# A change to a kernel

A Trainium2 kernel in raw Bass. Each change is traced through the code before it is run; then its result is given, and at the end why.

## The inputs

From the reference program:

~~~python
kernel_name = 'mk_sandwich_d1_jaxref_r8_afa092'
_drawn_inputs = setup_inputs
def setup_inputs(seed: int=0):
    np.random.seed(seed)
    _w = jnp.asarray
    def _L0_attn_setup():
        import jax, jax.numpy as jnp
        import numpy as np
        B, S, E, H = (4, 512, 128, 16)
        D = E // H
        def _phi(x):
            return jax.nn.elu(x) + 1.0
        key = jax.random.key(seed)
        k1, k2, k3 = jax.random.split(key, 3)
        x = jax.random.normal(k1, (B, S, E), dtype=jnp.float32)
        W_qkv = jax.random.normal(k2, (E, 3 * E), dtype=jnp.float32) * E ** (-0.5)
        b_qkv = jnp.zeros((3 * E,), dtype=jnp.float32)
        W_proj = jax.random.normal(k3, (E, E), dtype=jnp.float32) * E ** (-0.5)
        b_proj = jnp.zeros((E,), dtype=jnp.float32)
        return {'x': x, 'W_qkv': W_qkv, 'b_qkv': b_qkv, 'W_proj': W_proj, 'b_proj': b_proj}
    _L0_attn_in = _L0_attn_setup()
    def _L0_ffn_setup():
        import jax, jax.numpy as jnp
        import numpy as np
        EPS = 1e-05
        LN_EPS = 1e-05
        NUM_EXPERTS = 8
        TOP_K = 2
        HIDDEN = 128
        INTER = 256
        def _swiglu(x, wg, wu, wd):
            return jax.nn.silu(x @ wg) * (x @ wu) @ wd
        key = jax.random.key(seed)
        ks = jax.random.split(key, 10)
        B, S, H, I, E = (8, 512, HIDDEN, INTER, NUM_EXPERTS)
        std_h = 1.0 / np.sqrt(H)
        std_i = 1.0 / np.sqrt(I)
        return {'x': jax.random.normal(ks[0], (B, S, H), dtype=jnp.float32), 'ln_scale': jnp.ones((H,), dtype=jnp.float32), 'ln_bias': jnp.zeros((H,), dtype=jnp.float32), 'gate_w': jax.random.normal(ks[1], (E, H), dtype=jnp.float32) * 0.01, 'Wg': jax.random.normal(ks[2], (E, H, I), dtype=jnp.float32) * std_h, 'Wu': jax.random.normal(ks[3], (E, H, I), dtype=jnp.float32) * std_h, 'Wd': jax.random.normal(ks[4], (E, I, H), dtype=jnp.float32) * std_i, 'sWg': jax.random.normal(ks[5], (H, I), dtype=jnp.float32) * std_h, 'sWu': jax.random.normal(ks[6], (H, I), dtype=jnp.float32) * std_h, 'sWd': jax.random.normal(ks[7], (I, H), dtype=jnp.float32) * std_i}
    _L0_ffn_in = _L0_ffn_setup()
    _d = {'L0_attn_x': _L0_attn_in['x'], 'L0_attn_W_qkv': _L0_attn_in['W_qkv'], 'L0_attn_b_qkv': _L0_attn_in['b_qkv'], 'L0_attn_W_proj': _L0_attn_in['W_proj'], 'L0_attn_b_proj': _L0_attn_in['b_proj'], 'L0_ffn_ln_scale': _L0_ffn_in['ln_scale'], 'L0_ffn_ln_bias': _L0_ffn_in['ln_bias'], 'L0_ffn_gate_w': _L0_ffn_in['gate_w'], 'L0_ffn_Wg': _L0_ffn_in['Wg'], 'L0_ffn_Wu': _L0_ffn_in['Wu'], 'L0_ffn_Wd': _L0_ffn_in['Wd'], 'L0_ffn_sWg': _L0_ffn_in['sWg'], 'L0_ffn_sWu': _L0_ffn_in['sWu'], 'L0_ffn_sWd': _L0_ffn_in['sWd']}
    _x0 = _d['L0_attn_x']
    _d['L0_attn_x'] = jax.random.normal(jax.random.fold_in(jax.random.key(seed), 1), (8, 1024, 128), dtype=_x0.dtype)
    del _x0
    return _d
def setup_inputs(seed=0):
    import zlib
    import numpy as np
    out = dict(_drawn_inputs(seed))
    spreads = {'L0_attn_b_qkv': (0.0, 0.1),
     'L0_attn_b_proj': (0.0, 0.1),
     'L0_ffn_ln_scale': (1.0, 0.2),
     'L0_ffn_ln_bias': (0.0, 0.1)}
    factors = {}
    for name, (base, spread) in spreads.items():
        noise = np.random.default_rng([zlib.crc32(name.encode()), seed]).standard_normal(out[name].shape)
        drawn = base * np.exp(spread * noise) if base else spread * noise
        out[name] = jnp.asarray(drawn.astype(out[name].dtype))
    for name, factor in factors.items():
        out[name] = (out[name] * factor).astype(out[name].dtype)
    return out
~~~

## The kernel

This version passes the check below. Parts that the changes do not touch are left out, as marked.

~~~python
import concourse.bass as bass
from concourse import mybir
from contextlib import ExitStack
import math
P = 128
E = 128
B, S = 8, 1024
NT = S // P
HEADS, D = 16, 8
INTER = 256
IC = INTER // P
NE = 8
TOK = B * S
W = 2 * P
# ... lines 15 to 19 left out
TILES = 2
WSLOTS = 4
XDEEP = 4
# ... lines 23 to 27 left out
QU = 8
GROUPS = UNITS // QU
HALF = QU // 2
HALVES = UNITS // HALF
YB = 4
FIRST = 5
WINDOW = 2
N1 = 32
N2 = UNITS - N1
J1 = N1 // QU
# ... lines 38 to 50 left out
ROUTER_AT = tuple(range(43, 59))
PRODUCTS_AT = (40, 47, 58, 66)
# ... lines 53 to 56 left out
LATE = 2
STRAND = 6
SPLIT_STEP = 41
SEVENTH = B - 2
RANKS_OF = {5: SEVENTH, 21: B - 1}
T_AT = (14, 16)
LOGITS_AT = 18
COUNT_AT = 24
X_AHEAD = 3
SLOTS7_FROM = 5
MAIN_FROM = 5
ROUTER_FROM = 18
WEIGHTS_FROM = 21
SLOTS_FROM = 22
TABLE_FROM = 24
U_AFTER = 12
UT_AFTER = (14, 16)
EXP_AFTER = {4: SEVENTH, 20: B - 1}
# ... lines 75 to 81 stand in the diff
C_NORM_FROM = {0: 62, 1: 67}
C_NORM_STEP = 2
PACK_AT = 5
XNT_AT = 6
Q_AT = 6
XN_TILES = {1: range(0, 4), 2: range(4, 6), 4: range(6, 8)}
EXP_AT = 5
KEEP = 2 * NT * E + NT
def program(nc, x, w_qkv, b_qkv, w_proj, b_proj, ln_scale, ln_bias, gate_w, wg, wu, wd, swg, swu, swd, out):
    f32, f32r, bf16, i32 = mybir.dt.float32, mybir.dt.float32r, mybir.dt.bfloat16, mybir.dt.int32
    ALU, ACT, AX = mybir.AluOpType, mybir.ActivationFunctionType, mybir.AxisListType
    ds = bass.ds
    x_v = x.rearrange("b (p t) f -> b p (t f)", t=NT)
    out_v = out.rearrange("b (p t) f -> b p (t f)", t=NT)
    wgu_dram = nc.dram_tensor("wgu_dram", (NE, P, 2 * INTER), f32, kind="Internal").ap()
    slots_dram = nc.dram_tensor("slots_dram", (SLOTS, ROW), f32, kind="Internal").ap()
    routed_dram = nc.dram_tensor("routed_dram", (2 * TOK + PADS, E), f32, kind="Internal").ap()
    routed_v = routed_dram[0:2 * TOK, :].rearrange("(b p t) f -> b p (t f)", b=B, p=P)
    ctx = ExitStack()
    with ctx:
# ... lines 102 to 105 left out
        def sem(name):
            return ctx.enter_context(nc.semaphore(name))
# ... lines 108 to 112 left out
        ident = sb("ident", [P, P])
        ones = sb("ones", [P, P])
        ones_bf = sb("ones_bf", [P, 512], bf16)
# ... lines 116 to 136 left out
        pad_rows = sb("pad_rows", [P, TILES * NE, ROW])
# ... lines 138 to 142 left out
        spare_rows = keep[:, 4:6, :].rearrange("p b n -> p (b n)")[:, 0:TILES * NE * ROW].rearrange("p (e n) -> p e n", n=ROW)
# ... lines 144 to 174 left out
        total_bf = sb("total_bf", [P, NE], bf16)
# ... lines 176 to 188 left out
        xb = [xn, v1]
# ... lines 190 to 195 left out
        cnt = sb("cnt", [P, NE])
# ... lines 197 to 204 left out
        through = sb("through", [P, 1 + NE])
# ... lines 206 to 230 left out
        st_c = sb("st_c", [P, 2 * NT, 6])
        r_c = sb("r_c", [P, 2, 2 * NT])
        bank_t = [pb("bank_t0"), pb("bank_t1")]
        bank_p = [pb("bank_p0"), pb("bank_p1")]
        bank_g = [pb("bank_g0"), pb("bank_g1")]
        bank_h = [pb("bank_h0"), pb("bank_h1")]
        ring = [bank_g[0], bank_h[0], bank_g[1], bank_h[1]]
        w_loaded, sw_loaded, ew_loaded = sem("w_loaded"), sem("sw_loaded"), sem("ew_loaded")
        x_loaded = [sem("x_loaded0"), sem("x_loaded1")]
        consts = sem("consts")
        spares = sem("spares")
        w_out = sem("w_out")
        w_in = [sem(f"w_in{i}") for i in range(WSLOTS)]
        spare_in = sem("spare_in")
        setup = sem("setup")
        setup_ps = sem("setup_ps")
        zero_rows, bias_set, xn_dve = sem("zero_rows"), sem("bias_set"), sem("xn_dve")
        attn_ps, xnT_ps, q_ps, kv_ps, sum_ps = sem("attn_ps"), sem("xnT_ps"), sem("q_ps"), sem("kv_ps"), sem("sum_ps")
        uT_ps, logit_ps, rank_ps = sem("uT_ps"), sem("logit_ps"), sem("rank_ps")
        gate_ps, up_ps, y_ps, xbT_ps = sem("gate_ps"), sem("up_ps"), sem("y_ps"), sem("xbT_ps")
        cnt_ps = sem("cnt_ps")
        sgate_ps, sup_ps, sy_ps = sem("sgate_ps"), sem("sup_ps"), sem("sy_ps")
        xnT_sb, q_exp, kv_exp, uT_sb, r_done = sem("xnT_sb"), sem("q_exp"), sem("kv_exp"), sem("uT_sb"), sem("r_done")
        xbT_sb = sem("xbT_sb")
        ssilu, sy_sb = sem("ssilu"), sem("sy_sb")
        silu, y_sb = sem("silu"), sem("y_sb")
        y_normed = sem("y_normed")
        norm_done = sem("norm_done")
        u_dve, u_act, xn_act = sem("u_dve"), sem("u_act"), sem("xn_act")
        logit_read, rank_read = sem("logit_read"), sem("rank_read")
        dve = sem("dve")
        sp_passed = sem("sp_passed")
        dve_passed, pool_passed = sem("dve_passed"), sem("pool_passed")
        att_sb, pq_sb, pk_sb, kvm_sb = sem("att_sb"), sem("pq_sb"), sem("pk_sb"), sem("kvm_sb")
        x1_done = sem("x1_done")
        r_ready, oh_ready, slots_ready, rc_ready = sem("r_ready"), sem("oh_ready"), sem("slots_ready"), sem("rc_ready")
        hid_sb, yi_sb = sem("hid_sb"), sem("yi_sb")
        shid_sb = sem("shid_sb")
        pads_ready, table_ready = sem("pads_ready"), sem("table_ready")
        res_ready = sem("res_ready")
        lane_out = [sem("lane_out0"), sem("lane_out1"), sem("lane_out2"), sem("lane_out3")]
        pads_in = sem("pads_in")
        xb_in = [sem(f"xb_in{i}") for i in range(QU)]
        y_out = [[sem(f"y_out{i}_{t}") for t in range(TILES)] for i in range(YB)]
        stored = sem("stored")
# ... lines 276 to 282 stand in the diff
            return isinstance(b, int)
        def w_unit(i):
            return wgu[0][:, i % WSLOTS, :]
        def pair(b):
            places = [wgu[1][:, i * NE // 2:(i + 1) * NE // 2, :].rearrange("p e n -> p (e n)") for i in range(2)]
            places += [pad_rows[:, :, :].rearrange("p e n -> p (e n)")[:, 0:2 * NT * E], u_rows_[:, :, :, :].rearrange("p a t n -> p (a t n)")[:, 0:2 * NT * E]]
            return places[b % SLOTS_C].rearrange("p (t c n) -> p t c n", c=2, n=E)
        def late(b):
            return is_int(b) and b >= B - LATE
        def uT_at(b):
            return xnT if is_int(b) and b == B - 1 else uT
        def kept(b, a, z):
            return keep[:, ds(b, 1), a:z].rearrange("p b n -> p (b n)")
        def schedule(step):
            for s in range(B):
                step(s, s % 2)
# ... lines 299 to 305 stand in the diff
            return not is_int(b) or 0 <= b < B
        block = ctx.enter_context(nc.Block())
        @block.sync
        def _(sp):
            def load_x(b):
                if b >= 2:
                    sp.wait_ge(x_loaded[b % 2], 16 * (b // 2))
                sp.dma_start(kept(b, 0, NT * E), x_v[b, :, :]).then_inc(x_loaded[b % 2], 16)
            load_x(0)
            sp.dma_start(wqkv[:, :], w_qkv).then_inc(w_loaded, 16)
            for i in range(3):
                sp.dma_start(bias3[i:i + 1, :], b_qkv.rearrange("(a n) -> a n", a=1)).then_inc(w_loaded, 16)
            sp.dma_start(gate_t[:, :], gate_w.rearrange("e f -> f e"), allow_slow_non_contiguous=True).then_inc(w_loaded, 16)
            sp.dma_start(ln_sc[:, :], ln_scale.rearrange("(f a) -> f a", a=1)).then_inc(w_loaded, 16)
            sp.dma_start(ln_bi[:, :], ln_bias.rearrange("(f a) -> f a", a=1)).then_inc(w_loaded, 16)
            load_x(1)
            sp.dma_start(swgu[:, 0:INTER], swg).then_inc(sw_loaded, 16)
            sp.dma_start(swgu[:, INTER:2 * INTER], swu).then_inc(sw_loaded, 16)
# ... lines 324 to 350 left out
            def load_unit(n):
                i = n % QU
                row = sp.value_load(unit_row[0:1, n:n + 1], min_val=0, max_val=SLOTS - W)
                sp.dma_start(xb[i // HALF][:, TILES * (i % HALF):TILES * (i % HALF) + TILES, :],
                             slots_dram[ds(row, W), :].rearrange("(p t) n -> p t n", t=TILES)).then_inc(xb_in[i], 16)
            def load_pads():
                sp.wait_ge(pads_ready, 1)
                for e in range(NE):
                    row = sp.value_load(pad_i[0:1, e:e + 1], min_val=0, max_val=NE * CAP - W)
                    sp.dma_start(slots_dram[ds(row, W), :].rearrange("(p t) n -> p (t n)", t=TILES),
                                 pad_rows[:, TILES * e:TILES * e + TILES, :].rearrange("p t n -> p (t n)")).then_inc(pads_in, 16)
# ... lines 362 to 372 left out
            for lane in lane_out:
                sp.wait_ge(lane, 16 * (2 * NT // LANES) * FIRST)
# ... lines 375 to 380 left out
            for n in range(UNITS - WSLOTS):
                sp.wait_ge(up_ps, n + 1)
                if n + WSLOTS == N1:
# ... lines 384 to 389 left out
                if n + QU < N1 or N1 <= n < UNITS - QU:
                    load_unit(n + QU)
                if n == N1 - 1:
# ... lines 393 to 395 left out
                    for i in range(QU):
                        load_unit(N1 + i)
# ... lines 398 to 406 left out
            for b in range(FIRST, B - 1):
# ... lines 408 to 416 left out
        def _(pool):
# ... lines 418 to 422 left out
            link(g.memset(ident[:, :], 0.0))
            link(g.memset(ones[:, :], 1.0))
            link(g.memset(ones_bf[:, :], 1.0))
# ... lines 426 to 436 left out
            link(g.memset(total_bf[:, :], 0.0))
# ... lines 438 to 449 left out
            link(g.affine_select(out=ident[:, :], in_=ident[:, :], compare_op=ALU.not_equal, fill=1.0, base=0, pattern=[[-1, P]], channel_multiplier=1))
# ... lines 451 to 457 left out
            link(g.iota(spare_rows[:, :, E:E + 1], [[2, TILES * NE], [0, 1]], base=2 * TOK + 2 * NE * W, channel_multiplier=2 * TILES * NE, allow_small_or_imprecise_dtypes=True))
            link(g.iota(pad_rows[:, :, E:E + 1], [[2 * P, TILES * NE], [0, 1]], base=2 * TOK, channel_multiplier=2, allow_small_or_imprecise_dtypes=True))
# ... lines 460 to 462 left out
            def scatter(k, par):
                pool.wait_ge(slots_ready, k + 1)
                for i in range(2 * NT):
                    t, c = divmod(i, 2)
                    at = k * 2 * NT + i
                    if (i % LANES if k < FIRST else i) == 0 and at:
                        for lane in lane_out:
                            pool.wait_ge(lane, 16 * (at // LANES))
                    if k >= FIRST and i >= WINDOW:
# ... lines 472 to 474 left out
            def scatter_y(n):
# ... lines 476 to 478 left out
                for t in range(TILES):
                    pool.wait_ge(y_sb, TILES * n + t + 1)
                    at = TILES * k + t
# ... lines 482 to 493 left out
        def _(pe):
            mm = nc.tensor.matmul
            pe.wait_ge(consts, 1)
            def gate_sums():
                pe.wait_ge(setup_ps, 1)
                mm(bank_h[0][:, 0:NE], ones[:, :], gate_s[:, :], start=True, stop=True)
                mm(bank_h[0][:, NE:2 * NE], ln_bi_w[:, :], gate_t[:, :], start=True, stop=True).then_inc(setup_ps, 1)
            def attn(k, uses):
                pe.wait_ge(kvm_sb, of(k, 1, 1))
                pe.wait_ge(pq_sb, of(k, 2, 2))
                for i in uses:
# ... lines 505 to 508 left out
                    for h in range(2):
                        t = 2 * i + h
                        mm(bank_p[i % 2][:, 256 * h:256 * h + E + HEADS], pqT[:, t * P:(t + 1) * P], kvm[:, :], start=h == 0, stop=False)
                    sums = bank_p[i % 2][:, :].rearrange("p (h n) -> p h n", h=2)[:, :, E:E + HEADS]
                    mm(sums, ones_bf[:, 0:P], eps_z[:, :, :], start=False, stop=True).then_inc(attn_ps, 1)
            def transpose_xn(f):
                pe.wait_ge(xn_act, of(f, 1, 1))
                for i in range(2):
                    if f == 0 and i == 1:
                        pe.wait_ge(xn_dve, 1)
                    if has(f - 2):
# ... lines 520 to 523 left out
                    elif has(f - 1):
# ... lines 525 to 528 left out
                    for t in range(4 * i, 4 * i + 4):
                        last = nc.tensor.transpose(bank_t[i][:, (t % 4) * P:(t % 4 + 1) * P], xn[:, t, 0:E], ident[:, :])
                    last.then_inc(xnT_ps, 1)
            def queries(f):
                for i in range(2):
# ... lines 534 to 536 left out
                    if f == 0:
                        mm(bank_p[i][:, :], wqkv[:, 0:E], xnT[:, i * 512:(i + 1) * 512], start=True, stop=False)
                        pe.wait_ge(bias_set, 1)
                        mm(bank_p[i][:, :], bias_bf[:, 0:E], ones_bf[:, :], start=False, stop=True).then_inc(q_ps, 1)
                    else:
                        mm(bank_p[i][:, :], bias_bf[:, 0:E], ones_bf[:, :], start=True, stop=False)
                        mm(bank_p[i][:, :], wqkv[:, 0:E], xnT[:, i * 512:(i + 1) * 512], start=False, stop=True).then_inc(q_ps, 1)
            def keys_values(f):
                for i in range(4):
# ... lines 546 to 549 left out
                    for h in range(2):
                        t = 2 * i + h
                        o = bank_p[i % 2][:, 256 * h:256 * h + 256]
                        mm(o, ones_bf[:, 0:P], bias_bf[:, E:3 * E], start=True, stop=False)
                        last = mm(o, xnT[:, t * P:(t + 1) * P], wqkv[:, E:3 * E], start=False, stop=True)
                    last.then_inc(kv_ps, 1)
                for t in range(NT):
                    if t % 2 == 0:
                        pe.wait_ge(pk_sb, of(f, 4, t // 2 + 1))
                    last = mm(bank_t[0][:, 0:E + 1], pk[:, t, :], v1[:, t, 0:E + 1], start=t == 0, stop=t == NT - 1)
                last.then_inc(sum_ps, 1)
            def shared(m, par, stage, tiles=range(4)):
# ... lines 562 to 565 left out
                def gate_up(c, which):
                    bank = ring[(k + 2 * c + which) % 4]
                    last = mm(bank[:, :], swgu[:, which * INTER + c * P:which * INTER + (c + 1) * P], uT_at(m)[:, half * 512:(half + 1) * 512], start=True, stop=True)
                    last.then_inc(sup_ps if which else sgate_ps, 1)
# ... lines 570 to 580 left out
                if stage in (2, 5):
                    gate_up(1, 0)
                    if not first:
                        pe.wait_ge(sy_sb, of(m, 2, half))
                    gate_up(1, 1)
                if stage in (4, 6):
                    pe.wait_ge(shid_sb, of(m, 4, 2 * half + 2))
                    for t in tiles:
                        for c in range(IC):
                            last = mm(ring[k % 4][:, t * P:(t + 1) * P], hid_s[:, half, c, t * P:(t + 1) * P], swdn[:, c * E:(c + 1) * E], start=c == 0, stop=c == IC - 1)
                    if t == 3:
                        last.then_inc(sy_ps, 1)
            def transpose_u(k, par, uses):
                for i in uses:
                    pe.wait_ge(u_act if i else u_dve, of(k, 1, 1))
                    if i == 1 and has(k + 1):
                        pe.wait_ge(kvm_sb, of(k, 1, 2))
                    if i == 1 and k == B - 1:
                        pe.wait_ge(uT_sb, 2 * k + 1)
                    for t in range(4 * i, 4 * i + 4):
                        last = nc.tensor.transpose(u_bank(k, i)[:, (t % 4) * P:(t % 4 + 1) * P], u_row[par][:, t, 0:E], ident[:, :])
                    last.then_inc(uT_ps, 1)
            def logits(k):
# ... lines 604 to 615 stand in the diff
                for s in range(1, NT):
                    mm(o[:, 64 + s * NE:128], ones_bf[:, 0:P], oh[:, 0:(NT - s) * NE], start=False, stop=False)
                mm(o[:, 64:128], ones_bf[:, 0:P], total_bf[:, :].unsqueeze(1).to_broadcast([P, NT, NE]), start=False, stop=True).then_inc(rank_ps, 1)
            def step(s, par):
                m = s - 1
                if has(s):
                    keys_values(s)
                if has(m):
                    transpose_u(m, 1 - par, range(1))
                if has(s):
                    attn(s, range(2))
                own = has(m) and not late(m)
                for stage in range(STAGES):
                    if has(s + 1) and stage == XNT_AT:
                        transpose_xn(s + 1)
                    if own:
                        shared(m, 1 - par, stage, range(2) if stage == STAGES - 1 else range(4))
                    if stage < 2 and has(s):
# ... lines 634 to 639 stand in the diff
                    if has(s + 1) and stage == Q_AT:
                        queries(s + 1)
                    if own and stage == STAGES - 1:
                        shared(m, 1 - par, stage, range(2, 4))
# ... lines 644 to 649 stand in the diff
                    transpose_u(m, m % 2, [T_AT.index(n)])
                if n == LOGITS_AT:
                    pe.wait_ge(uT_sb, 2 * B)
                    logits(m)
                if n in RANKS_OF:
                    ranks(RANKS_OF[n])
                if n == COUNT_AT:
                    pe.wait_ge(oh_ready, B + 1)
                    mm(bank_t[1][:, 128:128 + NE], ones_bf[:, 0:P], total_bf[:, :], start=True, stop=True).then_inc(cnt_ps, 1)
            for _ in range(WARM):
                mm(bank_h[1][:, 0:P], ident[:, :], ident[:, :], start=True, stop=True)
            transpose_xn(0)
            pe.wait_ge(w_loaded, 16 * 7)
            queries(0)
            gate_sums()
            pe.wait_ge(sw_loaded, 16 * 3)
            schedule(step)
# ... lines 667 to 674 left out
            def transpose_x(x_bank_, i, j):
                k = i % QU
                pe.wait_ge(xb_in[k], (j + i // QU) * 16 + 16)
                for t in range(TILES):
                    last = nc.tensor.transpose(x_bank_[:, t * P:(t + 1) * P], xb[k // HALF][:, TILES * (k % HALF) + t, 0:E], ident[:, :])
                last.then_inc(xbT_ps, 1)
            def gate_up(j, n_, i, first):
                pe.wait_ge(w_in[i % WSLOTS], j * (16 * QU // WSLOTS) + 16 * (i // WSLOTS) + 16)
                for bank, which, done, read in ((bank_g, 0, gate_ps, silu), (bank_p, 1, up_ps, hid_sb)):
                    if not first or i >= 2:
                        pe.wait_ge(read, n_ - 1)
                    for c in range(IC):
                        last = mm(bank[i % 2][:, c * W:(c + 1) * W], w_unit(i)[:, which * INTER + c * P:which * INTER + (c + 1) * P], xbT[:, i % XDEEP, :], start=True, stop=True)
                    last.then_inc(done, 1)
            def down(n_, i, e, first):
                if not first:
                    pe.wait_ge(y_sb, TILES * n_ - TILES)
                bank = bank_h[i % 2]
                for t in range(TILES):
                    for c in range(IC):
                        last = mm(bank[:, t * E:(t + 1) * E], hid[:, i % XDEEP, c * W + t * P:c * W + (t + 1) * P],
                                  wdn[:, ds(e, 1), c * E:(c + 1) * E].rearrange("p e n -> p (e n)"), start=c == 0, stop=c == IC - 1)
                last.then_inc(y_ps, 1)
            def group(j, one, first, final):
                e = group_experts()
                for i in range(QU):
                    n_ = j * QU + i
                    if one:
                        last_batch(n_)
                    if not (final and i >= QU - X_AHEAD):
                        pe.wait_ge(xbT_sb, n_ + 3 if one else n_ + 2)
                        transpose_x(bank_t[0 if one else (i + X_AHEAD) % 2], i + X_AHEAD, j)
                    pe.wait_ge(xbT_sb, n_ + 1)
                    gate_up(j, n_, i, first)
                    if i == PACK_AT and not final:
                        load_pack(j + 1)
                    if not first or i >= 2:
                        down(n_ - 2, (i - 2) % QU, e[i - 2], first and one and i < 4)
                return e
            def drain(j, e):
                for i in (QU - 2, QU - 1):
                    n_ = j * QU + i
# ... lines 717 to 729 stand in the diff
                    drain(j, e)
                    pe.wait_ge(silu, MID)
                    pe.wait_ge(y_sb, TILES * MID)
                    late_stages(B - 2)
                    pe.wait_ge(sy_sb, 2 * (B - 1))
            drain(J1 - 1, e)
            pe.wait_ge(silu, N1)
            pe.wait_ge(y_sb, TILES * N1)
            late_stages(B - 1)
            pe.wait_ge(table_ready, 2)
            load_pack(J1)
            for n in range(X_AHEAD):
                if n >= 2:
                    pe.wait_ge(xbT_sb, N1 + n - 1)
                transpose_x(bank_t[n % 2], n, J1)
            pe.wait_ge(sy_sb, 2 * B)
            group(J1, False, True, False)
# ... lines 747 to 751 left out
        def _(act):
            A = nc.scalar.activation
            def xnT_of(f):
                for i in range(2):
                    act.wait_ge(xnT_ps, of(f, 2, i + 1))
                    A(xnT[:, i * 512:(i + 1) * 512], bank_t[i][:, :], ACT.Copy).then_inc(xnT_sb, 1)
# ... lines 758 to 767 left out
            def silu_of(n):
                act.wait_ge(gate_ps, n + 1)
                A(act_g[n % XDEEP], bank_g[n % 2][:, :], ACT.Silu).then_inc(silu, 1)
# ... lines 771 to 789 left out
            def step(s, par):
                if has(s):
                    exps_q(s)
                if has(s - 2) and not late(s - 2):
                    shared(s - 2, par, STAGES - 1)
                if has(s):
                    exps_kv(s)
                k = s - 1
                if has(k):
                    u_of(k, 1 - par)
                    uT_of(k, 0)
                own = has(k) and not late(k)
                for stage in range(STAGES):
                    if has(s + 1) and stage == XNT_AT:
# ... lines 804 to 806 left out
                    if has(k) and stage == 1:
                        uT_of(k, 1)
                    if has(s + 1) and stage in XN_TILES:
# ... lines 810 to 812 left out
            def shared(m, par, stage):
# ... lines 814 to 821 left out
                if stage in (4, 6):
                    act.wait_ge(sy_ps, of(m, 2, half + 1))
                    A(kept(m, (NT + 4 * half) * E, (NT + 4 * half + 4) * E), ring[k % 4][:, :], ACT.Copy).then_inc(sy_sb, 1)
# ... lines 825 to 838 left out
            n_zero = TILES * NE * ROW
# ... lines 840 to 844 left out
            def x_of(n):
                act.wait_ge(xbT_ps, n + 1)
                A(xbT[:, n % XDEEP, :], x_bank(n)[:, 0:W], ACT.Copy).then_inc(xbT_sb, 1)
            def y_of(n):
# ... lines 849 to 856 left out
                for t in range(TILES):
                    at = TILES * k + t
# ... lines 859 to 870 left out
            def units(a, z):
                for n in range(a, a + X_AHEAD):
                    x_of(n)
                for n in range(a, z):
# ... lines 875 to 880 left out
                    if n + X_AHEAD < z:
                        x_of(n + X_AHEAD)
# ... lines 883 to 886 left out
                    for g in early_norm:
                        if n >= C_NORM_FROM[g]:
                            for _ in range(C_NORM_STEP):
                                next(early_norm[g], None)
# ... lines 891 to 893 left out
            act.wait_ge(shid_sb, 4 * (B - LATE))
            act.wait_ge(pq_sb, 2 * B)
            units(0, N1)
            act.wait_ge(hid_sb, N1)
            late_stages(B - 1)
            act.wait_ge(shid_sb, 4 * B)
            units(N1, UNITS)
# ... lines 901 to 904 left out
        def _(dv):
            v = nc.vector
            base, n = [0], [0]
            def inc(ins):
                n[0] += 1
                ins.then_inc(dve, 1)
                return n[0]
            def wait(k=None):
                dv.wait_ge(dve, base[0] + (n[0] if k is None else k))
# ... lines 914 to 970 left out
            def weights_setup():
# ... lines 972 to 977 left out
                for i in range(3):
# ... lines 979 to 982 left out
                    c = inc(v.scalar_tensor_tensor(out=bias_acc[0:3, :], in0=bias_part[0:3, :], scalar=ident[0:3, i:i + 1], in1=bias_acc[0:3, :], op0=ALU.mult, op1=ALU.add))
# ... lines 984 to 990 left out
                v.tensor_copy(gate_b[:, :], bank_h[0][:, NE:2 * NE])
                v.scalar_tensor_tensor(out=gate_c[:, :], in0=bank_h[0][:, 0:NE], scalar=-1.0 / E, in1=gate_s[:, :], op0=ALU.mult, op1=ALU.add).then_inc(setup_ps, 1)
                yield
            def phi(f):
# ... lines 995 to 1006 left out
                v.tensor_tensor(kvm[:, 0:E].rearrange("p (h m) -> p h m", m=D), bank_t[0][:, 0:E].rearrange("p (h m) -> p h m", m=D),
                                head_mask[:, :].unsqueeze(2).to_broadcast([P, HEADS, D]), ALU.mult)
                v.tensor_scalar(kvm[:, E:E + HEADS], head_mask[:, :], bank_t[0][:, E:E + 1], None, ALU.mult).then_inc(kvm_sb, 1)
# ... lines 1010 to 1014 left out
            def products(m, par):
                for half in range(2):
                    for c in range(2):
                        count = of(m, 4, 2 * half + c + 1)
                        dv.wait_ge(ssilu, count)
                        dv.wait_ge(sup_ps, count)
                        if not (is_int(m) and m == 0):
                            dv.wait_ge(sy_ps, of(m, 2, half - 1))
                        v.tensor_tensor(hid_s[:, half, c, :], act_s[:, c, :], ring[(par * 2 + half + 2 * c + 1) % 4][:, :], ALU.mult).then_inc(shid_sb, 1)
                        yield
            def attention(f):
                for i in range(4):
# ... lines 1027 to 1031 left out
                    for h in range(2):
                        last = v.tensor_tensor(att[:, 2 * i + h, :].rearrange("p (h m) -> p h m", m=D), a[:, h, 0:E].rearrange("p (h m) -> p h m", m=D),
                                               zr[:, i % 2, h, :].unsqueeze(2).to_broadcast([P, HEADS, D]), ALU.mult)
                    last.then_inc(att_sb, 1)
                    yield
                dv.wait_ge(att_sb, of(f, 4, 4))
            def residual(k, par):
                x1 = kept(k, 0, NT * E).rearrange("p (t n) -> p t n", n=E)
                for t in range(NT):
                    last = v.scalar_tensor_tensor(out=x1[:, t, :], in0=att[:, t, :], scalar=r_a[:, t:t + 1], in1=kept(k, t * E, (t + 1) * E), op0=ALU.mult, op1=ALU.add)
                    if t < NT - 1:
                        yield
                last.then_inc(x1_done, 1)
# ... lines 1045 to 1073 left out
            def u_rows(k, par):
# ... lines 1075 to 1080 left out
                for t in range(NT // 2):
                    last = v.tensor_scalar(u_row[par][:, t, 0:E], kept(k, t * E, (t + 1) * E), r_r[par][:, NT + t:NT + t + 1], nb_r[par][:, t:t + 1], ALU.mult, ALU.add)
                    if t < NT // 2 - 1:
                        yield
                last.then_inc(u_dve, 1)
# ... lines 1086 to 1095 left out
            def router(m, par):
                dv.wait_ge(logit_ps, of(m, 1, 1))
                c = inc(v.tensor_tensor(lg[:, :, :], bank_t[1][:, 0:NT * NE].rearrange("p (t e) -> p t e", e=NE), bc(r_4[:, :]), ALU.mult))
# ... lines 1099 to 1143 left out
                yield
            def weights(m, par):
                dv.wait_ge(r_done, of(m, 1, 1))
                c = inc(v.tensor_reduce(esum[:, :], r_exp[:, :, 0:NE], AX.X, ALU.add))
                yield
                wait(c)
                c = inc(v.scalar_tensor_tensor(out=den[:, :], in0=esum[:, :], scalar=EPS, in1=r_exp[:, :, NE], op0=ALU.mult, op1=ALU.add))
                yield
                wait(c)
                c = inc(v.tensor_scalar(den[:, :], den[:, :], 1.0, None, ALU.add))
                yield
                wait(c)
                c = inc(v.reciprocal(u_row[par][:, :, E + 2], den[:, :]))
                yield
                wait(c)
                v.scalar_tensor_tensor(out=u_row[par][:, :, E + 3], in0=r_exp[:, :, NE], scalar=-1.0, in1=u_row[par][:, :, E + 2], op0=ALU.add, op1=ALU.mult).then_inc(slots_ready, 1)
                yield
# ... lines 1161 to 1168 stand in the diff
                c = inc(v.tensor_tensor(total[:, :], total[:, :], total_new[:, :], ALU.add))
                yield
                wait(c)
                inc(v.tensor_copy(total_bf[:, :], total[:, :]))
                inc(v.tensor_tensor(oh1[:, :, :], oh1[:, :, :], pos[:, :, :], ALU.mult))
                c = inc(v.tensor_tensor(oh2[:, :, :], oh2[:, :, :], pos[:, :, :], ALU.mult))
                yield
                wait(c)
                inc(v.tensor_reduce(slot_f[:, 0:NT], oh1[:, :, :], AX.X, ALU.add))
                c = inc(v.tensor_reduce(slot_f[:, NT:2 * NT], oh2[:, :, :], AX.X, ALU.add))
                yield
                wait(c)
                inc(v.tensor_copy(slot_i[par][:, :], slot_f[:, :]))
                yield
            def main(s, par):
                if has(s - 1):
                    yield from residual(s - 1, 1 - par)
                    yield from norms(s - 1, s + 1 if has(s + 1) else None, 1 - par)
                    yield from u_rows(s - 1, 1 - par)
                if has(s):
# ... lines 1189 to 1195 left out
            def nothing():
                return iter(())
            def numbers(a, z):
# ... lines 1199 to 1205 left out
                inc(v.tensor_scalar(unit_ei[:, at], unit_w[:, at], float(NE - 1), None, ALU.min))
                c = inc(v.tensor_scalar(unit_e[:, u], unit_w[:, at], float(NE - 1), None, ALU.min))
                yield
                wait(c)
                n_g = (z - a) // QU
                c = inc(v.tensor_tensor(own_terms[:, groups, :], unit_e[:, u].rearrange("p (g u) -> p g u", u=QU), powers[:, :].unsqueeze(1).to_broadcast([P, n_g, QU]), ALU.mult))
                yield
                wait(c)
                inc(v.tensor_reduce(own_f[:, groups], own_terms[:, groups, :], AX.X, ALU.add))
                before = unit_e[:, at].rearrange("p (g u) -> p g u", u=QU)
                c = inc(v.scalar_tensor_tensor(out=before_i[:, groups], in0=before[:, :, 1], scalar=float(NE), in1=before[:, :, 0], op0=ALU.mult, op1=ALU.add))
                yield
                wait(c)
                inc(v.tensor_copy(own_i[:, groups], own_f[:, groups]))
                c = inc(v.tensor_scalar(before_i[:, groups], before_i[:, groups], 3 * QU, None, ALU.logical_shift_left))
                yield
                wait(c)
# ... lines 1223 to 1229 stand in the diff
                wait(c)
                c = inc(v.tensor_scalar(tl_s[:, :], tl_i[:, :], 8, None, ALU.arith_shift_right))
                yield
                wait(c)
                c = inc(v.tensor_copy(tl[:, :], tl_s[:, :]))
                yield
                wait(c)
                inc(v.tensor_scalar(gain[:, :], tl[:, 0:NE], float(-W), float(CAP + (1 << SHIFT)), ALU.mult, ALU.add))
                c = inc(v.tensor_tensor(tl8[:, :, :], lower8[:, :, :], tl[:, 0:NE].unsqueeze(1).to_broadcast([P, NE, NE]), ALU.mult))
                yield
                wait(c)
                c = inc(v.tensor_reduce(cum[:, :], tl8[:, :, :], AX.X, ALU.add))
                yield
                wait(c)
                p1 = past[:, 0:N1 * NE].rearrange("p (u e) -> p u e", e=NE)
                c1 = inc(v.tensor_scalar(through[:, 1:1 + NE], cum[:, :], float(N1), None, ALU.min))
                c = inc(v.tensor_tensor(p1, unit_no[:, 0:N1].unsqueeze(2).to_broadcast([P, N1, NE]),
                                     cum[:, :].unsqueeze(1).to_broadcast([P, N1, NE]), ALU.is_ge))
                yield
                wait(c1)
                c1 = inc(v.tensor_tensor(length[:, NE:2 * NE], through[:, 1:1 + NE], through[:, 0:NE], ALU.subtract))
                wait(c)
                c = inc(v.tensor_tensor(p1, p1, gain[:, :].unsqueeze(1).to_broadcast([P, N1, NE]), ALU.mult))
                yield
                wait(c1)
                inc(v.scalar_tensor_tensor(out=starts[:, 0:NE], in0=length[:, NE:2 * NE], scalar=float(W), in1=expert_key[:, :], op0=ALU.mult, op1=ALU.add))
                inc(v.scalar_tensor_tensor(out=starts[:, NE:2 * NE], in0=tl[:, NE:2 * NE], scalar=float(W), in1=expert_key[:, :], op0=ALU.mult, op1=ALU.add))
                inc(v.tensor_tensor(length[:, 0:NE], tl[:, NE:2 * NE], length[:, NE:2 * NE], ALU.subtract))
                wait(c)
                c = inc(v.tensor_reduce(pk_sum[:, 0:N1], p1, AX.X, ALU.add))
                yield
                wait(c)
                c = inc(v.scalar_tensor_tensor(out=pk_i[:, 0:N1], in0=unit_no[:, 0:N1], scalar=float(W), in1=pk_sum[:, 0:N1], op0=ALU.mult, op1=ALU.add))
                yield
                wait(c)
                yield from numbers(0, N1)
            def table2():
                dv.wait_ge(cnt_ps, 1)
                c = inc(v.tensor_copy(cnt[:, :], bank_t[1][:, 128:128 + NE]))
                yield
                wait(c)
                inc(v.tensor_tensor(pad_f[:, :], cnt[:, :], region[:, :], ALU.add))
                inc(v.tensor_scalar(tl_i[:, 0:NE], cnt2[:, :], float(W - 1), None, ALU.add))
                c = inc(v.tensor_scalar(tl_i[:, NE:2 * NE], cnt[:, :], float(W - 1), None, ALU.add))
# ... lines 1274 to 1305 left out
                c = inc(v.tensor_reduce(pk_sum[:, N1:UNITS], p2, AX.X, ALU.add))
                yield
                wait(c)
                c = inc(v.scalar_tensor_tensor(out=pk_i[:, N1:UNITS], in0=first_row[:, :], scalar=key[:, 0:1], in1=pk_sum[:, N1:UNITS], op0=ALU.add, op1=ALU.add))
                yield
                wait(c)
                yield from numbers(N1, UNITS)
            def closing(m, tail):
                yield from slots(m, m % 2)
                for _ in tail:
                    yield
                dv.wait_ge(slots_ready, B)
                v.tensor_copy(total_bf[:, :], total[:, :]).then_inc(oh_ready, 1)
                yield
            def second_last(m):
                yield from slots(m, m % 2)
                yield from weights(m, m % 2)
            def some(strand, count):
                for _ in range(count):
# ... lines 1325 to 1330 stand in the diff
                        (x_first(1, 1) if is_int(s) and s == 0 else x_stats(s + 2, par) if has(s + 2) else nothing(), X_STATS_AT),
# ... lines 1332 to 1339 stand in the diff
                            next(side[1][0], None)
# ... lines 1341 to 1346 stand in the diff
                    yield i
                assert s <= SEVENTH or not any(next(strand, None) for strand, _ in side)
                for strand, _ in side:
                    for _ in strand:
                        pass
            for _ in x_first(0, 0):
                pass
            dv.wait_ge(norm_done, 1)
            for t in range(NT // 2, NT):
                last = v.tensor_scalar(xn[:, t, 0:E], kept(0, t * E, (t + 1) * E), r_r[0][:, 2 * NT + t:2 * NT + t + 1], nb_r[0][:, NT + t:NT + t + 1], ALU.mult, ALU.add)
            last.then_inc(xn_dve, 1)
            for _ in weights_setup():
                pass
            for s in range(B - 1):
                for _ in step(s, s % 2):
                    pass
            seventh = step(B - 1, (B - 1) % 2)
            for i in seventh:
                if i == SPLIT_STEP - 1:
                    break
            def tails(h):
                j, half, place = h // 2, h % 2, h % (2 * YB)
                x_ = xb[half]
                for k in range(half * HALF, (half + 1) * HALF):
                    dv.wait_ge(xb_in[k], j * 16 + 16)
# ... lines 1372 to 1374 left out
                own = unit_ef[:, h * HALF:(h + 1) * HALF].unsqueeze(2).to_broadcast([P, HALF, TILES])
                c = inc(v.tensor_tensor(other[:, place, :].rearrange("p (u t) -> p u t", t=TILES), x_[:, :, E + 1].rearrange("p (u t) -> p u t", t=TILES), own, ALU.not_equal))
# ... lines 1377 to 1439 left out
            def last_stage():
                yield from c_sums(0)
                for g in range(C_HELD):
                    sums = c_sums(g + 1) if g + 1 < C_HELD else iter(())
                    adds = c_add(0, n[0]) if g == C_HELD - 1 else iter(())
                    for i, _ in enumerate(c_scale(g)):
                        next(sums, None)
                        if i in C_ADD_AT:
                            next(adds, None)
# ... lines 1449 to 1458 left out
                for g in range(C_HELD, len(C_GROUPS)):
                    sums = c_sums(g + 1) if g < last_g else iter(())
                    for _ in c_scale(g):
                        next(sums, None)
# ... lines 1463 to 1472 left out
            pieces = [(0, seventh, min(RANKS_OF)), (SLOTS7_FROM, second_last(SEVENTH), T_AT[0]), (MAIN_FROM, main(B, B % 2), T_AT[0]),
                      (ROUTER_FROM, router(m, m % 2), max(RANKS_OF)), (WEIGHTS_FROM, some(tail, 4), N1),
                      (SLOTS_FROM, closing(m, tail), COUNT_AT), (TABLE_FROM, table2(), PADS_AFTER)]
            dv.wait_ge(sy_ps, 2 * (B - LATE))
            def strand(n_):
                steps = STRAND
                while pieces and n_ >= pieces[0][0] and steps:
                    steps -= 1
                    if next(pieces[0][1], pieces) is pieces:
                        assert n_ < pieces[0][2]
                        pieces.pop(0)
            for n_ in range(N1):
                unit(n_)
                strand(n_)
                if n_ == MID - 1:
                    dv.wait_ge(y_ps, MID)
                    for _ in products(B - 2, B % 2):
# ... lines 1490 to 1492 left out
            dv.wait_ge(y_ps, N1)
            for _ in products(B - 1, (B - 1) % 2):
# ... lines 1495 to 1498 left out
            for n_ in range(N1, UNITS):
                unit(n_)
                for _ in range(C_STRAND):
                    if n_ >= C_FROM and not held:
                        held = next(rest)
# ... lines 1504 to 1522 left out
~~~

## The check

Each version is built for the chip and then run in the instruction-level simulator with its race detector on. The run must end, and the outputs must be finite and agree with the reference within bounds. A version can fail by a data race, a semaphore race, a deadlock, NaN or inf, wrong values, a read of memory that it has not written, or a refusal by the build. The simulator fills memory that was never written with NaN and refuses most reads of bytes that still belong to an earlier tile. The race detector takes semaphore waits and drains, with what follows from them, as order. Queue order serves between TensorE's matmuls and transposes, except in the row-tile case below; on another engine it does not order a compute instruction's write after an earlier compute instruction's read, whatever the distance. It also counts as data races, when nothing orders them, two engines on one PSUM bank and 32-partition quadrant, reads included; two matmuls from different row tiles of one tiling mode into one bank and quadrant; and two Pool instructions in which different Q7 cores both read or both write the same 16 partitions, the cores being counted from each operand's start partition. A wait on an engine's compute instruction covers its earlier compute instructions. Most reads of SBUF or PSUM bytes last written under another tensor's name are refused, padding included.

## Change 1, to the kernel above

~~~diff
--- before.py
+++ after.py
@@ -75,7 +75,7 @@
 SCATTER_AFTER = (4, 20)
 MID = 8
 PADS_AFTER = 27
-TABLE1_AT = tuple(range(1, 36, 2))
+TABLE1_AT = {FIRST + 1: tuple(range(46, 64, 2)), FIRST + 2: tuple(range(1, 16))}
 C_LOAD_AT = (51, 53, 55, 57, 59)
 C_FROM = 53
 C_STRAND = 3
@@ -276,7 +276,6 @@
         minus_set = sem("minus_set")
         pair_in = [sem(f"pair_in{i}") for i in range(SLOTS_C)]
         pair_sum, pair_read = sem("pair_sum"), sem("pair_read")
-        count1 = sem("count1")
         def of(b, n, k=0):
             return b * n + k
         def is_int(b):
@@ -299,7 +298,8 @@
         def u_bank(k, i):
             return bank_t[1 if is_int(k) and k == B - 1 else 1 - i]
         def x_bank(n):
-            return bank_t[0 if n < N1 else n % 2]
+            return FIRST_BANKS[n] if n < X_AHEAD else bank_t[0 if n < N1 else n % 2]
+        FIRST_BANKS = (bank_h[0], bank_h[1], bank_g[1])
         def y_bank(n):
             return bank_h[n % 2]
         def has(b):
@@ -604,12 +604,14 @@
                 for t in range(NT):
                     if t % 4 == 0:
                         pe.wait_ge(uT_sb, of(k, 2, t // 4 + 1))
+                    if t == 0 and k == FIRST:
+                        mm(bank_t[1][:, 128:128 + NE], ones_bf[:, 0:P], total_bf[:, :], start=True, stop=True)
                     last = mm(bank_t[1][:, t * NE:(t + 1) * NE], uT_at(k)[:, t * P:(t + 1) * P], gate_c[:, :], start=True, stop=True)
                 last.then_inc(logit_ps, 1)
             def ranks(m):
                 pe.wait_ge(oh_ready, of(m, 1, 1))
                 o = bank_t[1]
-                if m in (FIRST, B - 1):
+                if m == B - 1:
                     mm(o[:, 128:128 + NE], ones_bf[:, 0:P], total_bf[:, :], start=True, stop=True)
                 oh = oh_bf[:, :, :].rearrange("p t e -> p (t e)")
                 mm(o[:, 64:128], tri[:, :], oh, start=True, stop=False)
@@ -634,6 +636,8 @@
                         attn(s, range(stage + 2, stage + 3))
                     if stage == 1 and has(m):
                         transpose_u(m, 1 - par, range(1, 2))
+                        if s == B - 1:
+                            first_rows()
                         logits(m)
                     if has(m) and stage == RANK_AT and m < SEVENTH:
                         ranks(m)
@@ -644,6 +648,13 @@
             def late_stages(m):
                 for stage in range(STAGES):
                     shared(m, m % 2, stage)
+            def first_rows():
+                pe.wait_ge(sy_sb, 2 * (B - LATE))
+                for n in range(X_AHEAD):
+                    pe.wait_ge(xb_in[n], 16)
+                    for t in range(TILES):
+                        last = nc.tensor.transpose(x_bank(n)[:, t * P:(t + 1) * P], xb[0][:, TILES * n + t, 0:E], ident[:, :])
+                    last.then_inc(xbT_ps, 1)
             def last_batch(n):
                 m = B - 1
                 if n in T_AT:
@@ -717,13 +728,8 @@
                     pe.wait_ge(hid_sb, n_ + 1)
                     down(n_, i, e[i], False)
             load_pack(0)
-            pe.wait_ge(sy_sb, 2 * (B - LATE))
             pe.wait_ge(att_sb, 4 * B)
             pe.wait_ge(uT_sb, 2 * (B - 1))
-            for n in range(X_AHEAD):
-                if n:
-                    pe.wait_ge(xbT_sb, n)
-                transpose_x(bank_t[0], n, 0)
             for j in range(J1):
                 e = group(j, True, j * QU in (0, MID), j == J1 - 1)
                 if (j + 1) * QU == MID:
@@ -1161,8 +1167,6 @@
             def slots(m, par):
                 dv.wait_ge(rank_ps, of(m, 1, 1))
                 wait(total_at[0])
-                if m == FIRST:
-                    v.tensor_copy(cnt[:, :], bank_t[1][:, 128:128 + NE]).then_inc(count1, 1)
                 if m == B - 1:
                     inc(v.tensor_copy(cnt2[:, :], bank_t[1][:, 128:128 + NE]))
                 v.tensor_tensor(pos[:, :, :], bank_t[1][:, 64:128].rearrange("p (t e) -> p t e", e=NE), per_e(region[:, :]), ALU.add).then_inc(rank_read, 1)
@@ -1223,7 +1227,10 @@
                 v.tensor_tensor(unit_pack[:, groups], own_i[:, groups], before_i[:, groups], ALU.bitwise_or).then_inc(table_ready, 1)
                 wait()
             def table1():
-                dv.wait_ge(count1, 1)
+                dv.wait_ge(logit_ps, FIRST + 1)
+                c = inc(v.tensor_copy(cnt[:, :], bank_t[1][:, 128:128 + NE]))
+                yield
+                wait(c)
                 inc(v.tensor_scalar(tl_i[:, 0:NE], cnt[:, :], 0.0, None, ALU.add))
                 c = inc(v.tensor_scalar(tl_i[:, NE:2 * NE], cnt[:, :], float(W - 1), None, ALU.add))
                 yield
@@ -1325,6 +1332,7 @@
                     next(strand)
                     yield
             phi_1 = phi(1)
+            table_1 = table1()
             def step(s, par):
                 phis = phi_1 if s == 1 else phi(s) if has(s) else nothing()
                 side = [(phis, PHI_1_AT if s == 1 else PHI_AT),
@@ -1332,8 +1340,7 @@
                         (weights(s - 2, par) if has(s - 2) and not late(s - 2) else nothing(), WEIGHTS_AT),
                         (router(s - 1, 1 - par) if has(s - 1) else nothing(), ROUTER_AT),
                         (slots(s - 1, 1 - par) if has(s - 1) and s <= SEVENTH else nothing(), SLOTS_AT),
-                        (products(s - 1, 1 - par) if has(s - 1) and not late(s - 1) else nothing(), PRODUCTS_AT),
-                        (table1() if s == FIRST + 2 else nothing(), TABLE1_AT)]
+                        (products(s - 1, 1 - par) if has(s - 1) and not late(s - 1) else nothing(), PRODUCTS_AT)]
                 if is_int(s) and s == 0:
                     for _ in side[0][0]:
                         for _ in range(FIRST_XNORM):
@@ -1341,6 +1348,8 @@
                 for i, _ in enumerate(main(s, par)):
                     if s == 0 and i in PHI_NEXT_AT:
                         next(phi_1)
+                    if i in TABLE1_AT.get(s, ()):
+                        next(table_1, None)
                     for strand, at in side:
                         if i in at:
                             next(strand, None)
~~~

### Trace

1. The hunks, in order.
 - `TABLE1_AT` becomes a dict: step 6 at 46, 48, …, 62 (9 places) and step 7 at 1..15 (15 places).
 - `count1` is removed.
 - `x_bank(n)` for n = 0, 1, 2 becomes `bank_h[0]`, `bank_h[1]`, `bank_g[1]`.
 - The count matmul into `bank_t[1][:,128:136]` moves from `ranks(5)` to the start of `logits(5)`.
 - `first_rows()` is called in PE step 7, stage 1, before `logits(6)`. It waits on `sy_sb` and `xb_in` and raises `xbT_ps`.
 - The three prologue transposes and their waits leave the start of the unit phase.
 - The `cnt` copy leaves `slots(5)` and becomes the first operation of `table1`, behind `logit_ps >= 6`.
 - `table_1` becomes one generator shared by steps 6 and 7.

2. Is `total_bf` the same value at the new place? `slots(4)` writes it in DVE step 5, and step 5 drains its strands with `for _ in strand: pass`. `u_rows(5)` in DVE step 6 then raises `u_dve` to 6. PE passes `pe.wait_ge(u_act if i else u_dve, of(k, 1, 1))` in `transpose_u(5)` before `logits(5)`. A wait on a DVE instruction covers its earlier ones, so the read is ordered. The next write is in `slots(5)`, behind `rank_ps >= 6`, which PE raises after the count matmul. The count covers batches 0..4 as before.

3. Does the count matmul disturb accumulation or another reader? `transpose_u(5)` with i = 0 wrote `bank_t[1]`. ACT's read of it is waited for by `pe.wait_ge(uT_sb, 11)` at t = 0, which stands before the new matmul. The Trainium skill's PSUM page says `first_mm` clears bits and not data. The eight logit matmuls are single groups on columns 0..63, so columns 128..135 keep their data. `ranks(5)` writes only 64..127, opening with `start=True`, and no group is open across it.

4. Is the DVE read at place 46 ordered against the next PE writes to `bank_t[1]`? The copy waits for `logit_ps >= 6`, which covers the count matmul, so the read follows the write. The next writer could be `ranks(5)`, behind `oh_ready >= 6`. Router advances once per place from 43, and `table_1` advances before the side strands at each place. At 46 the router has made at most three advances: the printed scaling of logits and two more. Its one-hot lines are left out, but a top-two selection is unlikely to finish in three dependent steps. With `oh_ready` after the copy, the bank is safe.

5. The other possible writer is `transpose_xn(7)` with i = 1 at stage 6. Its `has(f - 2)` waits are left out, and so is `RANK_AT`. If it waits for `rank_read >= 6`, raised by the `pos` instruction in `slots(5)`, it covers the copy, since `slots(5)` needs `rank_ps >= 6`, hence `ranks(5)`, hence the router's end. If it waits only for `logit_read`, raised at about place 43 or 44, and stands ahead of `ranks(5)` on PE, the copy at 46 would be uncovered. The printed lines do not decide this. `transpose_u` needs neither semaphore, because `u_dve` covers the previous `slots`, so the natural user of `rank_read` is `transpose_xn`. This stays the main residual risk.

6. Does `table1` finish? The printed yields before `numbers` are: count copy, `tl_i`, `tl_s`, `tl`, `gain`/`tl8`, `cum`, `p1`, `length`, `pk_sum`, `pk_i`, about ten. `numbers` adds four printed and one left out. The old schedule had 18 places; one more advance makes at most 19 if those 18 sufficed, and 24 are listed. `wait(c)` holds an absolute `dve` count, so resuming in step 7 is sound. Step 7 breaks at place 40, beyond 15. `cnt` has an increment and `wait(c)` before `tl_i` reads it.

7. Are the three new banks free when `first_rows()` writes? Step 7 has m = 6, and `late(6)` holds, so no `shared` runs. The last ring user is m = 5. `shared(5)` stage 6 waited for `shid_sb >= 24`, so the DVE products are done, and their ACT inputs before them. `pe.wait_ge(sy_sb, 2 * (B - LATE))` is 12, which covers ACT's last copy out of the ring. `gate_sums` and the warm-up are long finished. No collision.

8. Can `sy_sb = 12` arrive? ACT step 7 runs `shared(s - 2, par, STAGES - 1)` between `exps_q(7)` and `exps_kv(7)`. It needs `sy_ps >= 12`, raised by PE in step 6. Nothing in it needs PE step 7 stage 1. It closes.

9. Can `xb_in[0..2]` arrive while PE stands before `logits(6)`? SP needs the table and the lanes. DVE runs `table_1` at places 1..15 of step 7, while `router(6)`, which needs `logit_ps`, starts only at 43. SP waits for lanes at 16·4·5 = 320, which are scatters 0..4. `scatter(4)` needs `slots_ready >= 5` from `weights(4)` in DVE step 6, already drained. The buffers are `xb = [xn, v1]`: xn(7) is transposed in PE step 6, and v1 is last read by `keys_values(7)`, earlier on PE in step 7. SP's lines 375 to 380 are left out; a wait there on later PE work would deadlock, but the resources named require none. DVE's residual(6) at the early places needs attention(6), finished in step 6.

10. Data for these transposes: units 0..2 lie in `xb[0][:, 0:6]`, and `TILES * n + t` gives 0..5, matching `load_unit`. Each wait is 16, one full DMA increment. Reloads by `load_unit(n + QU)` come behind `up_ps >= n + 1`, later than these reads.

11. The unit phase without the prologue. ACT `x_of(0..2)` waits for `xbT_ps` 1..3 and reads `x_bank(n)[:, 0:W]` in the new banks. PE at n_ = 0 waits for `xbT_sb >= 3` before transposing unit 3 into `bank_t[0]`. Thus `bank_g[1]` has been read before `gate_up` of i = 1 writes it, and `bank_h[0]` and `bank_h[1]` before `down(0)` and `down(1)`. `bank_t[0]` last held u(6), whose read is covered by the kept `uT_sb >= 14`; `att_sb >= 32` is kept for `bank_p`. A middle trip, n_ = 10, waits for `xbT_sb >= 13` as before, and the last trips are unchanged.

12. Scratch in `table1` (such as `past`, `tl_i`) is now used in late step 6. Its declarations are left out, so an alias cannot be tested. The printed names are used only by the tables.

13. Weighing: no printed line produces a failure. The riskiest new access is the DVE read of `bank_t[1][:,128:136]` at place 46 against `transpose_xn(7)`; it closes if that transpose waits on `rank_read`, raised by the `pos` instruction. Second is `first_rows()` waiting on SP, closed by the table places 1..15 lying ahead of router's 43. A pass is expected, with a data race on `bank_t[1]` the likeliest alternative.

Verdict before the run: it passes the check (chance of passing: 70 in 100).

### Result

The version passed the check. It also gave the right result on a Trainium2 chip.

## Why change 1 passed

A near version failed with a data race:

~~~text
PsumBankConflict: PSUM bank conflict (core 0): DVE READ(bank_t1) and the earlier PE WRITE(bank_t1) both use PSUM bank 1, partitions 0-31, and nothing orders them: the earlier instruction is PE instruction #626 and engine DVE is only synchronized with PE instructions through #625.
Prior Instruction I-4440 :  PE Matmult out=[dt.float32@bank_t1_set+128:[[512, 128], [1, 8]]] in=[dt.bfloat16@total_bf_set:[[8, 128], [1, 8]], dt.bfloat16@ones_bf_set:[[512, 128], [1, 128]]] start_tensor_calc=True stop_tensor_calc=True tile_size=(128, 128) tile_position=(0, 0)  update:S[count_ps]++1
[cut]
~~~

From that version to this one:

~~~diff
--- before.py
+++ after.py
@@ -249,5 +249,5 @@
         uT_ps, logit_ps, rank_ps = sem("uT_ps"), sem("logit_ps"), sem("rank_ps")
         gate_ps, up_ps, y_ps, xbT_ps = sem("gate_ps"), sem("up_ps"), sem("y_ps"), sem("xbT_ps")
-        cnt_ps, count_ps = sem("cnt_ps"), sem("count_ps")
+        cnt_ps = sem("cnt_ps")
         sgate_ps, sup_ps, sy_ps = sem("sgate_ps"), sem("sup_ps"), sem("sy_ps")
         xnT_sb, q_exp, kv_exp, uT_sb, r_done = sem("xnT_sb"), sem("q_exp"), sem("kv_exp"), sem("uT_sb"), sem("r_done")
@@ -605,4 +605,6 @@
                     if t % 4 == 0:
                         pe.wait_ge(uT_sb, of(k, 2, t // 4 + 1))
+                    if t == 0 and k == FIRST:
+                        mm(bank_t[1][:, 128:128 + NE], ones_bf[:, 0:P], total_bf[:, :], start=True, stop=True)
                     last = mm(bank_t[1][:, t * NE:(t + 1) * NE], uT_at(k)[:, t * P:(t + 1) * P], gate_c[:, :], start=True, stop=True)
                 last.then_inc(logit_ps, 1)
@@ -638,6 +640,4 @@
                             first_rows()
                         logits(m)
-                        if m == FIRST:
-                            mm(bank_t[1][:, 128:128 + NE], ones_bf[:, 0:P], total_bf[:, :], start=True, stop=True).then_inc(count_ps, 1)
                     if has(m) and stage == RANK_AT and m < SEVENTH:
                         ranks(m)
@@ -1228,5 +1228,5 @@
                 wait()
             def table1():
-                dv.wait_ge(count_ps, 1)
+                dv.wait_ge(logit_ps, FIRST + 1)
                 c = inc(v.tensor_copy(cnt[:, :], bank_t[1][:, 128:128 + NE]))
                 yield
~~~

The easiest place to break was the new count matmul into `bank_t[1][:, 128:128 + NE]`. It shares its bank with the logits in columns 0 to 63. DVE's `router` reads those logits after `dv.wait_ge(logit_ps, of(m, 1, 1))`.

This version issues the matmul at `if t == 0 and k == FIRST:`, after the `uT_sb` wait and before all eight logit matmuls. The single `last.then_inc(logit_ps, 1)` therefore covers it. The router's read and `table1`'s copy, behind `dv.wait_ge(logit_ps, FIRST + 1)`, both follow every write.

The near version issued it after `logits(m)`, with its own `count_ps`. The message names PE #626, the matmul that updates `count_ps`, and says DVE is synchronized only through #625, likely the last logit matmul. The DVE read is likely the router's `lg` read, since `table1` waited for `count_ps` itself. Disjoint columns do not help.

The message and the Trainium skill's PSUM page give the same rule: different engines must be ordered per bank and 32-partition quadrant. Before the change the matmul stood in `ranks(5)`, behind `oh_ready`. The router raises that after its logit read, likely in left-out lines, and `rank_ps` covered the matmul.

The trace in hindsight. The forecast was right. Step 4 decided it, with "which covers the count matmul", but applied it only to the `cnt` copy. Step 3 asked about "another reader" and settled contents and `uT_sb`, without naming the router's logit read, the pair that likely failed nearby. Steps 4, 5, 9 and 12 rested on left-out lines or a guess: the router's end, the waits in `transpose_xn`, SP's waits and scratch aliases. The pass settles, for the checker, the race feared on `bank_t[1]`, the SP deadlock and the scratch. It does not show which semaphore `transpose_xn` uses.

To carry over. When a matmul is added to a PSUM bank that another engine reads, check that every such reader's wait covers it, or that the matmul waits for that read, even on other columns. A separate semaphore for the new result orders only its own reader and what follows that reader's wait.
